# A change to a kernel

A Trainium2 kernel in raw Bass. Each change is traced through the code before it is run; then its result is given, and at the end why.

## The inputs

From the reference program:

~~~python
kernel_name = 'mk_flamingo_gated_d4_seqx_r4_ddd3a8'
~~~

The reference program's inputs, by name, type and shape:

~~~text
x: float32 [4, 512, 256]
ctx_512: float32 [4, 64, 128]
g_xattn: float32 [4]
g_ffn: float32 [4]
L0_xattn_Wk: float32 [256, 256]
L0_xattn_bk: float32 [256]
L0_xattn_Wq: float32 [256, 256]
L0_xattn_bq: float32 [256]
L0_xattn_Wv: float32 [256, 256]
L0_xattn_bv: float32 [256]
L0_xattn_Wck: float32 [128, 256]
L0_xattn_bck: float32 [256]
L0_xattn_Wcq: float32 [256, 256]
L0_xattn_bcq: float32 [256]
L0_xattn_Wcv: float32 [128, 256]
L0_xattn_bcv: float32 [256]
L0_xattn_Wp: float32 [256, 256]
L0_xattn_bp: float32 [256]
L0_ffn_W_fc: float32 [1024, 256]
L0_ffn_b_fc: float32 [1024]
L0_ffn_A_fc: float32 [16, 256]
L0_ffn_B_fc: float32 [1024, 16]
L0_ffn_W_proj: float32 [256, 1024]
L0_ffn_b_proj: float32 [256]
L0_ffn_A_proj: float32 [16, 1024]
L0_ffn_B_proj: float32 [256, 16]
L1_xattn_Wq: float32 [256, 256]
L1_xattn_Wkv: float32 [512, 128]
L1_xattn_Wo: float32 [256, 256]
L1_ffn_W_in: float32 [256, 1024]
L1_ffn_b_in: float32 [1024]
L1_ffn_W_out: float32 [1024, 256]
L1_ffn_b_out: float32 [256]
L2_xattn_Wq: float32 [256, 256]
L2_xattn_bq: float32 [256]
L2_xattn_Wk: float32 [128, 256]
L2_xattn_bk: float32 [256]
L2_xattn_Wv: float32 [128, 256]
L2_xattn_bv: float32 [256]
L2_ffn_w_g: float32 [256, 8]
L2_ffn_c_fc: float32 [8, 256, 1024]
L2_ffn_c_proj: float32 [8, 1024, 256]
L3_xattn_ln1_g: float32 [256]
L3_xattn_ln1_b: float32 [256]
L3_xattn_ln2_g: float32 [256]
L3_xattn_ln2_b: float32 [256]
L3_xattn_a1_wq: float32 [16, 256, 32]
L3_xattn_a1_wk: float32 [16, 256, 32]
L3_xattn_a1_wv: float32 [16, 256, 32]
L3_xattn_a1_li1_w: float32 [512, 256]
L3_xattn_a1_li1_b: float32 [256]
L3_xattn_a1_lnx_g: float32 [256]
L3_xattn_a1_lnx_b: float32 [256]
L3_xattn_a1_lny_g: float32 [256]
L3_xattn_a1_lny_b: float32 [256]
L3_xattn_a1_ln3_g: float32 [256]
L3_xattn_a1_ln3_b: float32 [256]
L3_xattn_a1_li2_w: float32 [256, 1024]
L3_xattn_a1_li2_b: float32 [1024]
L3_xattn_a1_li3_w: float32 [1024, 256]
L3_xattn_a1_li3_b: float32 [256]
L3_xattn_a2_wq: float32 [16, 256, 32]
L3_xattn_a2_wk: float32 [16, 128, 32]
L3_xattn_a2_wv: float32 [16, 128, 32]
L3_xattn_a2_li1_w: float32 [512, 256]
L3_xattn_a2_li1_b: float32 [256]
L3_xattn_a2_lnx_g: float32 [256]
L3_xattn_a2_lnx_b: float32 [256]
L3_xattn_a2_lny_g: float32 [128]
L3_xattn_a2_lny_b: float32 [128]
L3_xattn_a2_ln3_g: float32 [256]
L3_xattn_a2_ln3_b: float32 [256]
L3_xattn_a2_li2_w: float32 [256, 1024]
L3_xattn_a2_li2_b: float32 [1024]
L3_xattn_a2_li3_w: float32 [1024, 256]
L3_xattn_a2_li3_b: float32 [256]
L3_ffn_gate_w: float32 [16, 256]
L3_ffn_gate_bias: float32 [16]
L3_ffn_gate_proj: float32 [16, 352, 256]
L3_ffn_up_proj: float32 [16, 352, 256]
L3_ffn_down_proj: float32 [16, 256, 352]
L3_ffn_shared_gate_w: float32 [704, 256]
L3_ffn_shared_up_w: float32 [704, 256]
L3_ffn_shared_down_w: float32 [256, 704]
~~~

## The kernel

This version passes the check below. Parts that the changes do not touch are left out, as marked.

~~~python
import concourse.bass as bass
from concourse import mybir
from contextlib import ExitStack
F32 = mybir.dt.float32
U32 = mybir.dt.uint32
BF16 = mybir.dt.bfloat16
ALU = mybir.AluOpType
ACT = mybir.ActivationFunctionType
AX, AXY = mybir.AxisListType.X, mybir.AxisListType.XY
RMAX = bass.bass_isa.ReduceOp.max
P = 128
B, T, C = 4, 512, 256
QT = T // P
# ... lines 14 to 19 left out
D0, D3 = 16, 32
SLOT = 32
G = H * SLOT // P
# ... lines 23 to 56 left out
def program(nc, x_in, ctxT_in, ctx_in, gates_in, packs_in, lora_in, rows_in, e2_in, e3_in,
            slots2, yslots2, slots3, yslots3, out):
    ctx = ExitStack()
    with ctx:
        def sems(stage, names):
            return dict(**{n: ctx.enter_context(nc.semaphore(f"{stage}_{n}")) for n in names.split()})
        LAY, at = {}, 0
# ... lines 64 to 73 left out
        arena = ctx.enter_context(nc.sbuf_tensor("arena", [P, at], F32))
        slot_of3 = ctx.enter_context(nc.sbuf_tensor("slot_of3", [P, TOPK3 * NT], U32))
        weight_row3 = ctx.enter_context(nc.sbuf_tensor("weight_row3", [P, NB3], U32))
        batch_row3 = ctx.enter_context(nc.sbuf_tensor("batch_row3", [P, 3], U32))
        batch_u = ctx.enter_context(nc.sbuf_tensor("batch_u", [P, NB3], U32))
        lane_u = ctx.enter_context(nc.sbuf_tensor("lane_u", [P, 1], U32))
        row_of2 = ctx.enter_context(nc.sbuf_tensor("row_of2", [P, 2 * NT], U32))
        spare_u = ctx.enter_context(nc.sbuf_tensor("spare_u", [P, 2 * NT], U32))
        slot_of2 = ctx.enter_context(nc.sbuf_tensor("slot_of2", [P, 2 * NT], U32))
# ... lines 83 to 85 left out
        def region(name, off=0, n=None):
            a, size = LAY[name]
            n = size - off if n is None else n
            assert off + n <= at - a
            return arena[:, a + off:a + off + n]
        def view(name, pattern, start=0, cols=None, **k):
            return region(name, start, cols).rearrange(pattern, **k)
        PS = ctx.enter_context(nc.psum_tensor("PS", [P, 8, 512], F32))
# ... lines 94 to 96 left out
        ident = region("ident")
# ... lines 98 to 105 left out
        qT = view("qT", "p (k n) -> p k n", n=T)
        kT = view("kT", "p (k n) -> p k n", n=T)
        hT = arena[:, LAY["qT"][0]:LAY["qT"][0] + FC * T].rearrange("p (k n) -> p k n", n=T)
# ... lines 109 to 112 left out
        turned2 = region("rows", L3ROWS, 4 * 256)
        xn_of = [xn, view("rows", "p (t c) -> p t c", L3ROWS + 4 * C, QT * C, c=C)]
        row = {n: region("rows", i * C, C) for i, n in enumerate(ROWS)}
        gbias = region("rows", len(ROWS) * C, E3)
        def pack_views(names, start, name):
            off = start
            res = {}
            for pk in names:
# ... lines 121 to 124 left out
                res[pk] = dict(**d)
# ... lines 126 to 133 left out
        def kv_views(name, off, d):
# ... lines 135 to 138 left out
            vb = both[:, :, T:w].rearrange("p b (r e) -> p b r e", r=H // 2)
            off += B * w
            mine = region(name, off, w)
            keys, vals = mine[:, 0:T].rearrange("p (c n) -> p c n", c=nch), mine[:, T:w]
            return dict(k=kb, v=vb, d=d, nch=nch, heads=heads, both=both, mine=mine, keys=keys, vals=vals), off + w
# ... lines 144 to 150 stand in the diff
        assert o1 + KC * T + 768 <= 10368
        ctxdup = region("ctx", 0, B * 2 * TC).rearrange("p (b j n) -> p b j n", b=B, j=2)
        ctxT = region("ctx", B * 2 * TC, B * TC)
        so = [0]
        def scratch(n):
            so[0] += n
            assert so[0] <= LAY["small"][1], so[0]
            return small[:, so[0] - n:so[0]]
        stats = scratch(QT * 6)
        mv = scratch(QT * 2)
        rstd = scratch(QT)
        varp = scratch(QT)
        nmax = scratch(64)
        rsum = scratch(64)
        rrec = scratch(64)
        amax = scratch(16)
        mhalf = scratch(4)
        em = scratch(2)
# ... lines 169 to 174 stand in the diff
        cround = scratch(1)
        wcomb = scratch(NT * NX3)
        aw = scratch(3 * 16)
        ax = scratch(16)
        mv3 = mv.rearrange("p (t k) -> p t k", k=2)
        ld = sems("ld", "zeroed x ctx small w0a w0f w1a w1f w2a w3a w3b w3g stored ctx3 rows")
# ... lines 181 to 185 left out
        class Chain:
            def __init__(self, eng, sem, base=0, it=None, per=0):
                self.eng, self.sem, self.base, self.it, self.per, self.n = eng, sem, base, it, per, 0
            def value(self, n):
                return self.base + (n if self.it is None else self.it * self.per + n)
# ... lines 191 to 198 left out
            def close(self):
                assert self.it is None or self.n == self.per, f"{self.sem}: {self.n} steps, {self.per} said"
# ... lines 201 to 207 left out
        def dve_norm(ch, it, src, dst, n=QT, first=0):
# ... lines 209 to 220 left out
        def pool_norm(pool, it, n=QT):
# ... lines 222 to 264 left out
        def dve_context(v, s, kv, bk, bv, tmp, ch):
            for c in range(kv["nch"]):
                v.wait_ge(s["kv_psum"], c + 1)
                src = PS[:, c, 0:B * TC].rearrange("p (b n) -> p b n", b=B)
                for x in range(kv["heads"]):
                    dst, mask = kv["k"][:, c, :, x, :], (group16, group32)[kv["d"] // 32][:, x:x + 1]
                    if bk is not None:
# ... lines 272 to 275 left out
            for b in range(B):
                v.wait_ge(s["kv_psum"], kv["nch"] + b + 1)
                src = PS[:, 4 + b, 0:H * kv["d"]]
                if bv is not None:
# ... lines 280 to 283 left out
                for j in range(2):
                    nc.vector.tensor_scalar(
                        vb[:, :, j, :], src.rearrange("p (r j e) -> p r j e", j=2, e=kv["d"])[:, :, j, :],
                        half[:, j:j + 1], None, ALU.mult).then_inc(s["kv_ready"], 1)
        half = region("in64")
        def kv_count(kv):
            return kv["nch"] * kv["heads"] + B * 2
        STEPS = [(g, t) for g in range(G) for t in range(QT)]
        NS = len(STEPS) * 4
        SELF_SEMS = ("proj_psum proj_act proj_dve scores nmax probs pT_psum pT_act pT_dve rrec av raw")
        def widths(t, causal):
            return (list(range(t + 1)), (t + 1) * P) if causal else (list(range(t, QT)), T)
        def span(kt, causal):
            return (kt * P, T) if causal else (0, (kt + 1) * P)
        def turned(kt, causal):
            lo, hi = span(kt, causal)
            n = (hi - lo) // P
            home = turned2 if n == 2 and causal else BYLEN[n]
            return home.rearrange("p (h q) -> p h q", h=4)
        def per_chunk(cfg):
            return SLOT // cfg["d"]
        def chunk_of(cfg, g):
# ... lines 306 to 315 stand in the diff
            c, rest = divmod(h, P // cfg["d"])
            return (c * QT + t) * (P // cfg["d"]) + rest
        def sums_of(cfg, c):
            n = QT * 4 * per_chunk(cfg)
            return slice(c * n, (c + 1) * n)
        def ring_of(cfg):
            ring, at_step = [], []
            for g, t in STEPS:
                mine = []
                for i, kt in enumerate(widths(t, cfg["causal"])[0]):
                    masked = not cfg["causal"] and kt == t
                    mine.append((len(ring), "d" if masked or i % 2 == 0 else "a", kt))
                    ring.append(mine[-1][1])
                c, p = chunk_of(cfg, g)
                out = None
                if t == QT - 1 and p == per_chunk(cfg) - 1:
                    out = (len(ring), c)
                    ring.append("d")
                at_step.append((mine, out))
            return ring, at_step
        def upto(e, ring, r):
            return ring[:r + 1].count(e)
        def outs_of(cfg):
            return [out_[0] for _, out_ in ring_of(cfg)[1] if out_ is not None]
# ... lines 340 to 348 stand in the diff
            ring = ring_of(cfg)[0]
            return dict(proj_psum=len(projections(cfg)), proj_act=sum(by_engine(cfg, "a")),
                        proj_dve=sum(by_engine(cfg, "d")), scores=NS, nmax=NS, probs=NS, pT_psum=len(ring),
                        pT_act=ring.count("a"), pT_dve=ring.count("d"), rrec=cfg["nch"], av=cfg["nch"],
                        raw=cfg["nch"])
        def tally(cfg, it, name, n):
            base = B * counts(cfg["after"])[name] if cfg["after"] else 0
            return it * counts(cfg)[name] + (base + n)
        def pe_project(pe, s, it, cfg, first, last):
            todo = projections(cfg)
            on_a, on_d = by_engine(cfg, "a"), by_engine(cfg, "d")
            nv, nk = H * cfg["d"], cfg["nq"] * P
            for i, (what, c) in list(enumerate(todo))[first:last]:
                if i >= 2:
                    if on_a[i - 2]:
                        pe.wait_ge(s["proj_act"], tally(cfg, it, "proj_act", sum(on_a[:i - 1])))
                    if on_d[i - 2]:
                        pe.wait_ge(s["proj_dve"], tally(cfg, it, "proj_dve", sum(on_d[:i - 1])))
                for k in range(KC):
                    if what == "v":
                        ins = nc.tensor.matmul(PS[:, 6 + i % 2, 0:nv], cfg["xkv"][:, k, c * P:(c + 1) * P],
                                               cfg["wv"][:, k * nv:(k + 1) * nv], start=k == 0, stop=k == KC - 1)
                    else:
                        w = cfg["w" + what][:, k * nk + c * P:k * nk + (c + 1) * P]
                        src = cfg["xq"] if what == "q" else cfg["xkv"]
                        ins = nc.tensor.matmul(PS[:, 6 + i % 2, :], w, src[:, k, :], start=k == 0, stop=k == KC - 1)
# ... lines 375 to 382 stand in the diff
                    if ring[r - 3] == "a":
# ... lines 384 to 389 stand in the diff
                    kts, w = widths(t, cfg["causal"])
# ... lines 391 to 399 stand in the diff
                    if cfg["causal"]:
# ... lines 401 to 410 stand in the diff
                    for r, e, kt in mine:
                        free_bank(r)
                        for hh in range(4):
# ... lines 414 to 444 stand in the diff
                    PS[:, 4 + r % 3, :].rearrange("p (h q) -> p h q", h=4))
        def act_project(act, s, it, cfg):
            for i, (what, c) in enumerate(projections(cfg)):
                if "a" in cfg["evac"][what]:
                    act.wait_ge(s["proj_psum"], tally(cfg, it, "proj_psum", i + 1))
                    cfg["act_" + what](c, 6 + i % 2).then_inc(s["proj_act"], 1)
        def act_self(act, s, it, cfg):
            ring, at_step = ring_of(cfg)
            def exp(n, hh):
                g, t = STEPS[n]
                w = widths(t, cfg["causal"])[1]
                m = n * 4 + hh
                act.wait_ge(s["nmax"], tally(cfg, it, "nmax", m + 1))
                if m >= 6:
                    act.wait_ge(s["pT_psum"], tally(cfg, it, "pT_psum", at_step[(m - 6) // 4][0][-1][0] + 1))
                col = sum_col(cfg, t, head_of(cfg, g, hh)[2])
                nc.scalar.activation(PRB[m % 6][:, 0:w], PS[:, hh, 0:w], ACT.Exp, bias=nmax[:, m:m + 1],
                                     accum_out=rsum[:, col:col + 1]).then_inc(s["probs"], 1)
            def turn(n, first, count):
                t = STEPS[n][1]
                mine = [x for x in at_step[n][0] if x[1] == "a"]
                for r, _, kt in mine[first:first + count]:
                    act.wait_ge(s["pT_psum"], tally(cfg, it, "pT_psum", r + 1))
                    to, of = turn_copy(cfg, r, kt, t)
                    nc.scalar.activation(to, of, ACT.Copy).then_inc(s["pT_act"], 1)
            for n in range(len(STEPS) + 1):
                for half in range(2):
                    if n < len(STEPS):
                        exp(n, 2 * half)
# ... lines 474 to 486 stand in the diff
            ring, at_step = ring_of(cfg)
            def top(n, hh):
                w = widths(STEPS[n][1], cfg["causal"])[1]
                m = n * 4 + hh
                v.wait_ge(s["scores"], tally(cfg, it, "scores", m + 1))
                nc.vector.tensor_reduce(nmax[:, m:m + 1], PS[:, hh, 0:w], AX, ALU.max, negate=True
                                        ).then_inc(s["nmax"], 1)
            def turn(n, first, count):
                t = STEPS[n][1]
                mine = [x for x in at_step[n][0] if x[1] == "d"]
                for r, _, kt in mine[first:first + count]:
                    v.wait_ge(s["pT_psum"], tally(cfg, it, "pT_psum", r + 1))
                    to, of = turn_copy(cfg, r, kt, t)
                    if not cfg["causal"] and kt == t:
                        ins = nc.vector.tensor_tensor(to, of, region("later").unsqueeze(1).to_broadcast([P, 4, P]),
                                                      ALU.mult)
                    else:
                        ins = nc.vector.tensor_copy(to, of)
                    ins.then_inc(s["pT_dve"], 1)
            for n in range(len(STEPS) + 1):
                if n < len(STEPS):
                    top(n, 0)
                    top(n, 1)
                if n >= 1:
                    turn(n - 1, 0, 1)
# ... lines 512 to 517 stand in the diff
                        between(n)
                    out_ = at_step[n - 1][1]
                    if out_ is not None:
                        r, c = out_
                        v.wait_ge(s["probs"], tally(cfg, it, "probs", n * 4))
                        if c >= 1:
                            v.wait_ge(s["pT_psum"], tally(cfg, it, "pT_psum", outs_of(cfg)[c - 1] + 1))
                        share = rrec[:, sums_of(cfg, c)]
                        ch.link(nc.vector.reciprocal(share, rsum[:, sums_of(cfg, c)]))
# ... lines 527 to 532 stand in the diff
                                                ).then_inc(s["pT_dve"], 1)
        CROSS_SEMS = "mine q_psum q scores shifted probs pT_psum pT folded shares av share_psum share y"
        def shares_of(c):
            return region(("yT", "xn")[c // 2], c % 2 * T, T)
        def share_of(c):
            return region("Pr", c * T, T)
        def av_bank(kv, c):
            return 2 + c if kv["nch"] == 2 else (6, 7, 4, 5)[c]
        def pT_of(kv, r):
            c, rest = divmod(r, P // (2 * kv["d"]))
            half, slot = divmod(rest, kv["heads"] // 2)
            return region(("PT", "y")[half], (c * kv["heads"] // 2 + slot) * T, T)
        def keys_of(kv, b, rows, c):
            if b is None:
                return kv["keys"][rows, c, :]
            return kv["k"][rows, c, b].rearrange("p h n -> p (h n)")
        def values_of(kv, b, cols):
            return kv["vals"][:, cols] if b is None else kv["v"][:, b].rearrange("p r e -> p (r e)")[:, cols]
# ... lines 551 to 558 left out
        def pe_cross_scores(pe, s, it, cfg, b, t):
# ... lines 560 to 565 left out
            for c in range(kv["nch"]):
                for half in range(2):
                    rows = slice(64 * half, 64 * half + 64)
                    ins = nc.tensor.matmul(PS[:, 2 * (t % 2) + half, c * per:(c + 1) * per],
                                           cfg["q"][rows, c, t * P:(t + 1) * P], keys_of(kv, b, rows, c),
                                           start=True, stop=True)
            ins.then_inc(s["scores"], 1)
        def pe_cross_turns(pe, s, it, cfg, b):
            for t in range(QT):
# ... lines 575 to 577 left out
                for r in range(H // 2):
                    ins = nc.tensor.transpose(PS[:, 4 + r // 4, (r % 4) * P:(r % 4 + 1) * P],
                                              region("Pr", (t % 2) * 1024 + r * P, P), ident)
                    if r % 4 == 3:
                        ins.then_inc(s["pT_psum"], 1)
                if t + 2 < QT:
                    pe_cross_scores(pe, s, it, cfg, b, t + 2)
        def pe_cross_values(pe, s, it, cfg, b):
# ... lines 586 to 589 left out
            pairs, rows = P // (2 * d), 2 * d
            for c in range(nch):
                for i in range(pairs):
                    r = c * pairs + i
                    ins = nc.tensor.matmul(PS[rows * i:rows * (i + 1), av_bank(kv, c), :],
                                           values_of(kv, b, slice(r * rows, (r + 1) * rows)),
                                           pT_of(kv, r), start=True, stop=True)
                ins.then_inc(s["av"], n4)
                if c == 0:
                    pe.wait_ge(s["shares"], it * 4 + 4)
# ... lines 600 to 611 left out
        def act_cross_probs(act, s, it):
# ... lines 613 to 617 left out
            for t in range(QT):
                if t + 1 < QT:
                    exp(t + 1)
                for i in range(2):
                    act.wait_ge(s["pT_psum"], (it * QT + t) * 2 + i + 1)
# ... lines 623 to 625 left out
        def act_cross_shares(act, s, it, cfg):
            n4 = 4 // cfg["kv"]["nch"]
            for c in range(cfg["kv"]["nch"]):
                act.wait_ge(s["share_psum"], it * 4 + (c + 1) * n4)
                nc.scalar.activation(share_of(c), PS[:, c, :], ACT.Copy).then_inc(s["share"], n4)
# ... lines 631 to 654 left out
        def dve_cross_shift(v, s, it, t, ch):
            v.wait_ge(s["scores"], it * QT + t + 1)
            if t >= 2:
                v.wait_ge(s["pT_psum"], (it * QT + t - 1) * 2)
# ... lines 659 to 666 left out
        def dve_cross_shares(v, s, it, cfg, ch, mine):
# ... lines 668 to 675 left out
            for c in range(nch):
                n = P // d
                of = rrec.rearrange("p (t h) -> p t h", t=QT)[:, :, c * n:(c + 1) * n]
                nc.vector.tensor_copy(shares_of(c).rearrange("p (t h e) -> p t h e", t=QT, e=d),
                                      of.unsqueeze(3).to_broadcast([P, QT, n, d])).then_inc(s["shares"], n4)
        def dve_cross_y(v, s, it, cfg, ch):
            kv = cfg["kv"]
            n4 = 4 // kv["nch"]
            for c in range(kv["nch"]):
                v.wait_ge(s["av"], it * 4 + (c + 1) * n4)
# ... lines 686 to 692 left out
        OUT_SEMS = "out_psum res"
        def pe_out(s, cfg, bank0=0):
# ... lines 695 to 701 left out
        def dve_join(v, s, it, b, gate, ch, biased=None):
# ... lines 703 to 711 left out
        def dve_residual(v, s, it, b, bank0, gate, bias, ch, src=None):
# ... lines 713 to 746 left out
        def act_gelu(act, s, it, cfg):
            for f in range(FC):
                act.wait_ge(s["h_psum"], it * FC + f + 1)
                nc.scalar.activation(hT[:, f, :], PS[:, f % 4, :], ACT.Gelu, bias=cfg["b1"][:, f:f + 1]).then_inc(s["h"], 1)
# ... lines 751 to 757 left out
        lora = arena[0:RANK, LAY["Pr"][0]:LAY["Pr"][0] + 2 * (FF + C)]
# ... lines 759 to 767 left out
        def dve_lora(v):
            v.wait_ge(sq["lora_psum"], 1)
            for j, w in enumerate((w0f["wfc"], w0f["wproj"])):
# ... lines 771 to 775 left out
        def plain_copy_act():
            nc.scalar.activation(xT[:, 0, :], PS[:, 6, :], ACT.Copy).then_inc(xf["xT_act"], 1)
# ... lines 778 to 781 left out
        def scaled_copies(g, bb, g2=None, b2=None):
            def a():
                ins = nc.scalar.activation(xT[:, 0, :], PS[:, 6, :], ACT.Identity, bias=bb[:, 0:1], scale=g[:, 0:1])
                if g2 is not None:
                    ins = nc.scalar.activation(xT2[:, 0, :], PS[:, 6, :], ACT.Identity, bias=b2[:, 0:1],
                                               scale=g2[:, 0:1])
                ins.then_inc(xf["xT_act"], 1)
            def d():
                ins = nc.vector.tensor_scalar(xT[:, 1, :], PS[:, 7, :], g[:, 1:2], bb[:, 1:2], ALU.mult, ALU.add)
                if g2 is not None:
# ... lines 792 to 796 left out
        V0 = region("V", 0, QT * H * SLOT).rearrange("p (t h x e) -> p t h x e", t=QT, h=H // 2, x=2)
        V3 = region("V", 0, QT * H * D3).rearrange("p (t c) -> p t c", t=QT)
# ... lines 799 to 802 left out
        def dve_biases(v, ch):
            v.wait_ge(cst["shifted"], 1)
            ch.link(nc.vector.tensor_copy(bqm[:, 4:8], PS[:, 3, 1:8:2]))
            nc.vector.tensor_scalar(bqm[:, 0:4:2], w0["bq"][:, 0:4:2], D0 ** -0.5, None, ALU.mult)
            nc.vector.tensor_scalar(bqm[:, 1:4:2], bqm[:, 4:6], D0 ** -0.5, None, ALU.mult)
            nc.vector.tensor_tensor(bk0, w0["bk"][:, 0:4:2], bqm[:, 6:8], ALU.add).then_inc(cst["masks"], 1)
        def q0_on_act(c, bank):
            for p in range(2):
# ... lines 811 to 818 stand in the diff
            for x in range(2):
                ins = nc.vector.tensor_tensor(V0[:, t, :, x, x * D0:(x + 1) * D0], of[:, :, x, :], bias[:, :, x, :],
                                              ALU.add)
# ... lines 822 to 837 stand in the diff
        c0f = dict(w1=w0f["wfc"], w2=w0f["wproj"], b1=w0f["bfc"],
                  copy_x_act=plain_copy_act, copy_x_dve=plain_copy_dve)
        c1c = dict(kv=kv1, norm=True, wq=w1["wq"], bq=None, scale=D0 ** -0.5, q=q1, q_on="da", adds=False,
                  copy_x_act=plain_copy_act, copy_x_dve=plain_copy_dve)
        c1o = dict(nch=2, wo=w1["wo"])
        s0k, s1k = sems("kv0", "kv_psum kv_ready"), sems("kv1", "kv_psum kv_ready")
        ss, sc_, so_, sf = (sems("self", SELF_SEMS), sems("cross", CROSS_SEMS), sems("outproj", OUT_SEMS),
# ... lines 845 to 849 left out
        STAGE = {n: i + 1 for i, n in enumerate("l01 l1ffn l2a route2 l2moe l3a route3".split())}
        sd = sems("l1ffn", "win_psum win_act win_dve amax amax_all scale xq_act xq h_psum h hq_act hq out_psum "
                           "used")
        w1f = W["w1f"]
        Hall = arena[:, LAY["kv"][0]:LAY["kv"][0] + FC * B * T].rearrange("p (f n) -> p f n", f=FC)
        assert FC * B * T <= LAY["kv"][1] + LAY["wa"][1]
# ... lines 856 to 858 left out
        def pe_l1ffn(pe):
# ... lines 860 to 862 left out
            for k in range(KC):
                for f in range(FC):
                    ins = nc.tensor.transpose(PS[:, 2 * k + f // 4, (f % 4) * P:(f % 4 + 1) * P],
                                              w1f["winT"][:, f * C + k * P:f * C + (k + 1) * P], ident)
# ... lines 867 to 889 left out
        def act_l1ffn(act):
            s = sd
            act.wait_ge(s["win_psum"], 1)
            nc.scalar.activation(win[:, 0:FF], PS[:, 0:2, :].rearrange("p a n -> p (a n)"), ACT.Copy
                                 ).then_inc(s["win_act"], 1)
            with act.Fori(0, B) as b:
                act.wait_ge(xf["xT_psum"], XT(b + J_D))
                nc.scalar.activation(XNT[:, 0, rows_of(b)], PS[:, 6, :], ACT.Copy).then_inc(xf["xT_act"], 1)
            act.wait_ge(s["scale"], 1)
            act.wait_ge(xf["xT_act"], J_D + B)
            act.wait_ge(xf["xT_dve"], J_D + B)
            with act.Fori(0, B) as b:
                for k in range(KC):
                    ins = nc.scalar.activation(XNT[:, k, rows_of(b)], XNT[:, k, rows_of(b)], ACT.Identity, bias=cround,
                                               scale=ax[:, 11:12])
# ... lines 905 to 910 left out
            act.wait_ge(s["scale"], 2)
            for b in range(B):
                for f in range(FC):
# ... lines 914 to 918 left out
                    nc.scalar.activation(hT[:, f, :], Hall[:, f, b * T:(b + 1) * T], ACT.Identity, bias=cround,
                                         scale=ax[:, 15:16]).then_inc(s["hq_act"], 1)
# ... lines 921 to 927 left out
        def dve_scale(v, i, ch):
# ... lines 929 to 933 left out
            nc.vector.reciprocal(ax[:, c + 3:c + 4], ax[:, c + 2:c + 3]).then_inc(sd["scale"], 1)
        def dve_l1ffn(v, base):
            s = sd
            v.memset(scratch(1), 0.0).then_inc(s["h"], 4)
# ... lines 938 to 989 left out
            v.memset(scratch(1), 0.0).then_inc(done, 1)
            return ch.after()
        s2 = sems("l2a", "kv_psum kv q_psum q vb scores shifted probs pT_psum pT heads")
# ... lines 993 to 997 left out
        def pe_l2a(pe):
# ... lines 999 to 1008 left out
            with pe.Fori(0, B) as b:
# ... lines 1010 to 1024 left out
                ins.then_inc(s["pT_psum"], 1)
# ... lines 1026 to 1032 left out
        def act_l2a(act):
            s = s2
            with act.Fori(0, B) as b:
# ... lines 1036 to 1039 left out
                act.wait_ge(s["pT_psum"], b + 1)
                nc.scalar.activation(pT2, PS[:, 1, 0:2 * P], ACT.Copy).then_inc(s["pT"], 1)
        def dve_l2a(v, base):
# ... lines 1043 to 1088 left out
            v.memset(scratch(1), 0.0).then_inc(done, 1)
# ... lines 1090 to 1125 left out
        def act_logits(act, cfg):
            for b in range(B):
# ... lines 1128 to 1130 left out
                nc.scalar.activation(cfg["xts"][b][:, 0, :], PS[:, (6, 2)[b % 2], :], ACT.Copy).then_inc(xf["xT_act"], 1)
# ... lines 1132 to 1177 left out
        def dve_route2(v, base):
# ... lines 1179 to 1240 left out
            for name, n in (("copied", 1), ("o_psum", 1)):
                V.memset(scratch(1), 0.0).then_inc(s[name], n)
            V.memset(scratch(1), 0.0).then_inc(done, 1)
            return ch.after()
        def dve_route3(v, base):
# ... lines 1246 to 1250 left out
            V.memset(scratch(1), 0.0).then_inc(s["extra"], 1)
# ... lines 1252 to 1332 left out
            V.memset(scratch(1), 0.0).then_inc(s["copied"], 3)
            V.memset(scratch(1), 0.0).then_inc(s["acc"], 4)
            V.memset(scratch(1), 0.0).then_inc(s["used"], 1)
            V.memset(scratch(1), 0.0).then_inc(done, 1)
# ... lines 1337 to 1371 left out
        def sp_moe2(sp):
# ... lines 1373 to 1378 left out
            def rows(e):
# ... lines 1380 to 1469 left out
        def dve_combine2(v):
# ... lines 1471 to 1482 left out
            v.memset(scratch(1), 0.0).then_inc(done, 1)
        def pool_scatter2(pool):
# ... lines 1485 to 1488 left out
            for k in range(2):
                for t in range(NT):
                    at_ = bass.IndirectOffsetOnAxis(ap=slot_of2[:, k * NT + t:k * NT + t + 1], axis=0)
                    nc.gpsimd.indirect_dma_start(out=slots2, out_offset=at_, in_=XN[:, t, :], in_offset=None
                                                 ).then_inc(s["scattered"], 16)
        def pool_moe2(pool):
# ... lines 1495 to 1503 left out
            for q in range(2):
                for k in range(2):
                    for t in range(q * NT // 2, (q + 1) * NT // 2):
                        at_ = bass.IndirectOffsetOnAxis(ap=row_of2[:, k * NT + t:k * NT + t + 1], axis=0)
# ... lines 1508 to 1567 left out
        def sp_moe3(sp):
            s = s3m
            def rows(j, i):
# ... lines 1571 to 1665 left out
        carrier3 = scratch(1)
        def pool_moe3(pool):
            s = s3m
            def weights(j, i):
# ... lines 1670 to 1672 left out
                at_ = bass.IndirectOffsetOnAxis(ap=batch_row3[:, i:i + 1], axis=0)
                nc.gpsimd.indirect_dma_start(out=wbuf3[i], out_offset=None, in_=e3_in.rearrange("e p n -> (e p) n"),
                                             in_offset=at_).then_inc(s[f"w{i}"], 16)
# ... lines 1676 to 1684 left out
            for k in range(TOPK3):
                for t in range(NT):
                    at_ = bass.IndirectOffsetOnAxis(ap=slot_of3[:, k * NT + t:k * NT + t + 1], axis=0)
                    nc.gpsimd.indirect_dma_start(out=slots3, out_offset=at_, in_=XN3[:, t, :], in_offset=None
# ... lines 1689 to 1697 left out
            for q in range(B):
                for k in range(TOPK3):
                    for t in range(q * QT, (q + 1) * QT):
                        at_ = bass.IndirectOffsetOnAxis(ap=slot_of3[:, k * NT + t:k * NT + t + 1], axis=0)
                        nc.gpsimd.indirect_dma_start(out=yk3[:, k, t, :], out_offset=None, in_=yslots3, in_offset=at_
                                                     ).then_inc(s[f"gathered{q}"], 16)
# ... lines 1704 to 1710 stand in the diff
        c3f = dict(w1=w3["li2"], w2=w3["li3"], b1=w3["bh"], copy_x_act=ca, copy_x_dve=cd)
        ca, cd = scaled_copies(w3b["xg"], w3b["xb"])
        c3c = dict(kv=kv3, norm=True, wq=w3b["wq"], bq=None, scale=D3 ** -0.5, q=qT, q_on="dada", adds=False,
                  copy_x_act=ca, copy_x_dve=cd)
        c3p = dict(nch=4, wo=w3b["li1"])
        ca, cd = scaled_copies(w3b["g3"], w3b["b3"])
        c3g = dict(w1=w3b["li2"], w2=w3b["li3"], b1=w3b["bh"], copy_x_act=ca, copy_x_dve=cd)
        ctok = region("ctx", 0, B * CC).rearrange("p (b c) -> p b c", b=B)
        ctx3 = xT.rearrange("p k n -> p (k n)")[:, 0:B * 2 * TC]
        def pe_context3(pe):
            pe.wait_ge(ld["w3b"], 16)
            pe.wait_ge(s3k["tok"], 1)
            for b in range(B):
                ins = nc.tensor.transpose(PS[:, 0, b * P:(b + 1) * P], xn[:, b, 0:CC], ident)
# ... lines 1725 to 1741 left out
        def dve_add(v, s, it, bank0, terms, bias, ch):
            ch.link(nc.vector.tensor_tensor(xo, terms[0], bias.unsqueeze(1).to_broadcast([P, QT, C]), ALU.add))
            for x in terms[1:]:
                ch.link(nc.vector.tensor_tensor(xo, xo, x, ALU.add))
            for i in range(2):
                v.wait_ge(s["out_psum"], it * 2 + i + 1)
                prod = PS[:, bank0 + i, :].rearrange("p (t c) -> p t c", t=2)
                tiles = slice(2 * i, 2 * i + 2)
# ... lines 1750 to 1752 left out
        def dve_l3a(v, base):
# ... lines 1754 to 1760 left out
            def batch_row(b, ch, last=False):
                nb, j = b * 6 + N_G, b * 4 + J_G
                v.wait_ge(xf["xT_psum"], XT(j))
                c3s["copy_x_dve"]()
                dve_project(v, ss, b, c3s)
                dve_self(v, ss, b, c3s, ch)
# ... lines 1767 to 1773 left out
                nc.vector.tensor_copy(kv3["mine"], kv3["both"][:, bass.ds(b, 1), :].rearrange("p b w -> p (b w)")
                                      ).then_inc(sc_["mine"], 1)
# ... lines 1776 to 1794 left out
            v.wait_ge(ld["rows"], 16)
# ... lines 1796 to 1803 left out
            v.memset(scratch(1), 0.0).then_inc(done, 1)
# ... lines 1805 to 1814 left out
        def _(sp):
# ... lines 1816 to 1818 left out
            sp.dma_start(region("rows", 0, L3ROWS), every[0:L3ROWS].partition_broadcast(P)).then_inc(ld["small"], 16)
# ... lines 1820 to 1833 left out
            sp.dma_start(region("rows", L3ROWS), every[L3ROWS:NROWS].partition_broadcast(P)).then_inc(ld["rows"], 16)
# ... lines 1835 to 1852 left out
        def _(pool):
# ... lines 1854 to 1860 left out
                return g.affine_select(out=out, in_=out, compare_op=op, fill=fill, base=base, pattern=pattern,
                                       channel_multiplier=mult)
            g.memset(ident, 0.0)
            g.memset(region("causal"), 0.0)
            g.memset(mhalf, -0.5)
# ... lines 1866 to 1871 stand in the diff
            g.iota(spare_u[:, :], pattern=[[P, 2 * NT]], base=S2, channel_multiplier=1)
            for name in ("ones", "later", "upto", "in16", "in64", "lower"):
                last = g.memset(region(name), 1.0)
            link(last)
            link(select(ident, [[-1, P]], ALU.not_equal, 1.0, 0, 1))
            link(select(region("causal"), [[-1, P]], ALU.is_ge, NEG, 0, 1))
            link(select(region("later"), [[-1, P]], ALU.is_gt, 0.0, 0, 1))
            link(select(region("upto"), [[1, P]], ALU.is_ge, 0.0, 0, -1))
# ... lines 1880 to 1882 left out
            g.tensor_copy(ident16[:, :], ident)
            g.tensor_copy(causal16[:, :], region("causal"))
# ... lines 1885 to 1898 left out
            def quantise_w1():
                pool.wait_ge(sq["w1scale"], 1)
                for i, w in enumerate((w1f["winT"], w1f["wout"])):
# ... lines 1902 to 1951 left out
        def _(pe):
# ... lines 1953 to 1967 left out
            def project(b, first, last):
                pe_project(pe, ss, b, c0s, first, last)
# ... lines 1970 to 1976 left out
            for a in range(0, B, 2):
                for b in (a, a + 1):
                    pe_x_here(pe, J01(0, b))
                    project(b, 0, first_q(c0s))
                    if b == a and a:
# ... lines 1982 to 1988 stand in the diff
                    for t in range(2):
                        pe_cross_scores(pe, sc_, X01(0, b), c0c, b, t)
                    pe_cross_turns(pe, sc_, X01(0, b), c0c, b)
                    if b == a:
# ... lines 1993 to 2034 left out
            nc.tensor.matmul(PS[:, 0, 0:2 * NT * E2], region("upto"), masks, start=True, stop=True)
            nc.tensor.matmul(PS[:, 1, 0:2 * NT * E2], ones, masks, start=True, stop=True
                             ).then_inc(s2m["rank_psum"], 1)
            pe.wait_ge(done, STAGE["route2"])
            pe_moe2(pe)
            pe_context3(pe)
            pe.wait_ge(ld["w3a"], 16)
# ... lines 2042 to 2048 stand in the diff
                pe_ffn(pe, sf, b * 2 + B, j + 1, c3f)
                pe_features(pe, j + 2)
                pe_cross_q(pe, sc_, b + 2 * B, c3c)
                pe.wait_ge(sc_["mine"], b + 1)
                for t in range(2):
# ... lines 2054 to 2062 left out
            nc.tensor.matmul(PS[:, 0, 0:NT * E3], region("upto"), chosen3, start=True, stop=True)
# ... lines 2064 to 2070 left out
        def _(act):
# ... lines 2072 to 2080 left out
            for a in range(0, B, 2):
                for b in (a, a + 1):
                    act_project(act, ss, b, c0s)
                    act_self(act, ss, b, c0s)
# ... lines 2085 to 2131 left out
        def _(v):
# ... lines 2133 to 2154 left out
                    ins = nc.vector.tensor_scalar(w, w, inv if op == "scale" else first, sc if op == "back" else second,
                                                  op0, op1)
# ... lines 2157 to 2236 left out
            v.memset(scratch(1), 0.0).then_inc(done, 1)
# ... lines 2238 to 2252 left out
def kernel(**inputs):
# ... lines 2254 to 2292 left out
    rows = [x0["bv"], x0["bcv"], x0["bp"], f0["b_proj"], f1["b_out"], x2["bv"], x3["ln1_g"], x3["ln1_b"],
# ... lines 2294 to 2318 left out
    scratch = [nc.dram_tensor(name, (n, C), F32, kind="Internal").ap()
# ... lines 2320 to 2326 left out
~~~

## The check

Each version is built for the chip and then run in the instruction-level simulator with its race detector on. The run must end, and the outputs must be finite and agree with the reference within bounds. A version can fail by a data race, a semaphore race, a deadlock, NaN or inf, wrong values, a read of memory that it has not written, or a refusal by the build. The simulator fills memory that was never written with NaN and refuses most reads of bytes that still belong to an earlier tile. The race detector takes semaphore waits and drains, with what follows from them, as order. Queue order serves between TensorE's matmuls and transposes, except in the row-tile case below; on another engine it does not order a compute instruction's write after an earlier compute instruction's read, whatever the distance. It also counts as data races, when nothing orders them, two engines on one PSUM bank and 32-partition quadrant, reads included; two matmuls from different row tiles of one tiling mode into one bank and quadrant; and two Pool instructions in which different Q7 cores both read or both write the same 16 partitions, the cores being counted from each operand's start partition. A wait on an engine's compute instruction covers its earlier compute instructions. Most reads of SBUF or PSUM bytes last written under another tensor's name are refused, padding included.

## Change 1, to the kernel above

~~~diff
--- before.py
+++ after.py
@@ -144,7 +144,7 @@
         kv0, o1 = kv_views("kv", 0, D0)
         kv1, o1 = kv_views("kv", o1, D0)
         kv3, o3 = kv_views("kv", KV3_OFF, D3)
-        assert LAY["kv"][0] + o3 <= at, (LAY["kv"][0] + o3, at)
+        assert LAY["kv"][0] + o3 + 4 * T <= at, (LAY["kv"][0] + o3, at)
         q1 = region("kv", o1, KC * T).rearrange("p (c n) -> p c n", c=KC)
         folds = [region("kv", o1 + KC * T, 512), region("kv", o1 + KC * T + 512, 256), region("kT", 2 * T, 512)]
         folds3 = [region("xT", 0, 512), region("xT", 512, 256), region("kT", 2 * T, 512)]
@@ -169,6 +169,7 @@
         parity = scratch(2)
         group16 = scratch(4)
         group32 = scratch(2)
+        nothing = scratch(1)
         bqm = scratch(8)
         bk0 = scratch(2)
         carrier = scratch(1)
@@ -306,10 +307,12 @@
             return g // per_chunk(cfg), g % per_chunk(cfg)
         def head_of(cfg, g, hh):
             c, turn = chunk_of(cfg, g)
+            strip = (0, 2, 1, 3)[hh]
+            rows = slice(64 * (strip // 2), 64 * (strip // 2) + 64)
             if per_chunk(cfg) == 1:
-                return c, c, 4 * c + hh
-            half = (hh % 2) ^ turn
-            return 2 * c + half, c, 8 * c + 4 * half + hh
+                return qT[rows, c, :], cfg["keys"][strip % 2][rows, c, :], 4 * c + strip
+            half = (strip % 2) ^ turn
+            return qT[rows, 2 * c + half, :], cfg["keys"][strip % 2][rows, c, :], 8 * c + 4 * half + strip
         def strip_of(cfg, h):
             return h * cfg["d"] % P // SLOT * SLOT
         def sum_col(cfg, t, h):
@@ -340,9 +343,11 @@
         def y_done(cfg, it, c):
             return tally(cfg, it, "pT_dve", upto("d", ring_of(cfg)[0], outs_of(cfg)[c]))
         def projections(cfg):
-            return [("k", c) for c in range(cfg["nq"])] + [("v", t) for t in range(QT)] + [("q", c) for c in range(cfg["nq"])]
+            return [(what, c) for what in "kq" for c in range(cfg["nq"])] + [("v", t) for t in range(QT)]
         def first_q(cfg):
-            return cfg["nq"] + QT
+            return cfg["nq"]
+        def first_v(cfg):
+            return 2 * cfg["nq"]
         def by_engine(cfg, e):
             return [e in cfg["evac"][what] for what, _ in projections(cfg)]
         def counts(cfg):
@@ -375,8 +380,8 @@
                 ins.then_inc(s["proj_psum"], 1)
         def pe_self(pe, s, it, cfg, ring_free=None):
             on_a, on_d = by_engine(cfg, "a"), by_engine(cfg, "d")
-            pe.wait_ge(s["proj_act"], tally(cfg, it, "proj_act", sum(on_a)))
-            pe.wait_ge(s["proj_dve"], tally(cfg, it, "proj_dve", sum(on_d)))
+            pe.wait_ge(s["proj_act"], tally(cfg, it, "proj_act", sum(on_a[:first_v(cfg)])))
+            pe.wait_ge(s["proj_dve"], tally(cfg, it, "proj_dve", sum(on_d[:first_v(cfg)])))
             ring, at_step = ring_of(cfg)
             def free_bank(r):
                 if r >= 3:
@@ -384,6 +389,33 @@
                         pe.wait_ge(s["pT_act"], tally(cfg, it, "pT_act", upto("a", ring, r - 3)))
                     else:
                         pe.wait_ge(s["pT_dve"], tally(cfg, it, "pT_dve", upto("d", ring, r - 3)))
+            def values(m):
+                g = STEPS[m][0]
+                mine, out_ = at_step[m]
+                last = mine[-1][0]
+                pe.wait_ge(s["pT_act"], tally(cfg, it, "pT_act", upto("a", ring, last)))
+                pe.wait_ge(s["pT_dve"], tally(cfg, it, "pT_dve", upto("d", ring, last)))
+                c, p = chunk_of(cfg, g)
+                if p == 0 and c >= 1:
+                    pe.wait_ge(s["raw"], tally(cfg, it, "raw", c))
+                order = range(QT) if cfg["causal"] else range(QT - 1, -1, -1)
+                for i, kt in enumerate(order):
+                    lo, hi = span(kt, cfg["causal"])
+                    for hh in range(4):
+                        h = head_of(cfg, g, hh)[2]
+                        at_ = strip_of(cfg, h)
+                        ins = nc.tensor.matmul(PS[at_:at_ + SLOT, 7, lo:hi], cfg["values"](kt, h),
+                                               turned(kt, cfg["causal"])[:, hh, :], start=p == 0 and i == 0,
+                                               stop=p == per_chunk(cfg) - 1 and i == QT - 1)
+                if out_ is not None:
+                    ins.then_inc(s["av"], 1)
+                    r, c = out_
+                    free_bank(r)
+                    pe.wait_ge(s["rrec"], tally(cfg, it, "rrec", c + 1))
+                    for t in range(QT):
+                        ins = nc.tensor.transpose(PS[:, 4 + r % 3, t * P:(t + 1) * P],
+                                                  cfg["shares"][:, t * P:(t + 1) * P], ident)
+                    ins.then_inc(s["pT_psum"], 1)
             for n in range(len(STEPS) + 1):
                 if n < len(STEPS):
                     g, t = STEPS[n]
@@ -391,9 +423,8 @@
                     for hh in range(4):
                         if n >= 1:
                             pe.wait_ge(s["probs"], tally(cfg, it, "probs", (n - 1) * 4 + hh + 1))
-                        rows = slice(SLOT * hh, SLOT * hh + SLOT)
-                        qc, kc, _ = head_of(cfg, g, hh)
-                        ins = nc.tensor.matmul(PS[:, hh, 0:w], qT[rows, qc, t * P:(t + 1) * P], kT[rows, kc, 0:w],
+                        q, k, _ = head_of(cfg, g, hh)
+                        ins = nc.tensor.matmul(PS[:, hh, 0:w], q[:, t * P:(t + 1) * P], k[:, 0:w],
                                                start=True, stop=not cfg["causal"])
                         if not cfg["causal"]:
                             ins.then_inc(s["scores"], 1)
@@ -401,10 +432,15 @@
                         for hh in range(4):
                             nc.tensor.matmul(PS[:, hh, t * P:w], ident16[:, :], causal16[:, :], start=False, stop=True
                                              ).then_inc(s["scores"], 1)
+                if n == 0:
+                    pe_project(pe, s, it, cfg, first_v(cfg), len(projections(cfg)))
+                if n == 1:
+                    pe.wait_ge(s["proj_dve"], tally(cfg, it, "proj_dve", sum(on_d)))
+                if n >= 2 and STEPS[n - 2][1] == QT - 1:
+                    values(n - 2)
                 if n >= 1:
                     m = n - 1
-                    g, t = STEPS[m]
-                    mine, out_ = at_step[m]
+                    mine = at_step[m][0]
                     pe.wait_ge(s["probs"], tally(cfg, it, "probs", m * 4 + 4))
                     if m == 0 and ring_free is not None:
                         ring_free()
@@ -414,31 +450,7 @@
                             ins = nc.tensor.transpose(PS[:, 4 + r % 3, hh * P:(hh + 1) * P],
                                                       PRB[(m * 4 + hh) % 6][:, kt * P:(kt + 1) * P], ident)
                         ins.then_inc(s["pT_psum"], 1)
-                    if t == QT - 1:
-                        last = mine[-1][0]
-                        pe.wait_ge(s["pT_act"], tally(cfg, it, "pT_act", upto("a", ring, last)))
-                        pe.wait_ge(s["pT_dve"], tally(cfg, it, "pT_dve", upto("d", ring, last)))
-                        c, p = chunk_of(cfg, g)
-                        if p == 0 and c >= 1:
-                            pe.wait_ge(s["raw"], tally(cfg, it, "raw", c))
-                        order = range(QT) if cfg["causal"] else range(QT - 1, -1, -1)
-                        for i, kt in enumerate(order):
-                            lo, hi = span(kt, cfg["causal"])
-                            for hh in range(4):
-                                h = head_of(cfg, g, hh)[2]
-                                at_ = strip_of(cfg, h)
-                                ins = nc.tensor.matmul(PS[at_:at_ + SLOT, 7, lo:hi], cfg["values"](kt, h),
-                                                       turned(kt, cfg["causal"])[:, hh, :], start=p == 0 and i == 0,
-                                                       stop=p == per_chunk(cfg) - 1 and i == QT - 1)
-                    if out_ is not None:
-                        ins.then_inc(s["av"], 1)
-                        r, c = out_
-                        free_bank(r)
-                        pe.wait_ge(s["rrec"], tally(cfg, it, "rrec", c + 1))
-                        for t in range(QT):
-                            ins = nc.tensor.transpose(PS[:, 4 + r % 3, t * P:(t + 1) * P],
-                                                      cfg["shares"][:, t * P:(t + 1) * P], ident)
-                        ins.then_inc(s["pT_psum"], 1)
+            values(len(STEPS) - 1)
         def turn_copy(cfg, r, kt, t):
             lo, _ = span(kt, cfg["causal"])
             return (turned(kt, cfg["causal"])[:, :, t * P - lo:(t + 1) * P - lo],
@@ -474,13 +486,14 @@
                         exp(n, 2 * half + 1)
                     if n >= 1:
                         turn(n - 1, half, 1)
-                if n >= 1 and at_step[n - 1][1] is not None:
-                    c = at_step[n - 1][1][1]
-                    act.wait_ge(s["av"], tally(cfg, it, "av", c + 1))
-                    nc.scalar.activation(qT[:, c, :], PS[:, 7, :], ACT.Copy).then_inc(s["raw"], 1)
-        def dve_project(v, s, it, cfg):
+                for m in ([n - 2] if n >= 2 else []) + ([n - 1] if n == len(STEPS) else []):
+                    if at_step[m][1] is not None:
+                        c = at_step[m][1][1]
+                        act.wait_ge(s["av"], tally(cfg, it, "av", c + 1))
+                        nc.scalar.activation(qT[:, c, :], PS[:, 7, :], ACT.Copy).then_inc(s["raw"], 1)
+        def dve_project(v, s, it, cfg, whats="kq"):
             for i, (what, c) in enumerate(projections(cfg)):
-                if "d" in cfg["evac"][what]:
+                if "d" in cfg["evac"][what] and what in whats:
                     v.wait_ge(s["proj_psum"], tally(cfg, it, "proj_psum", i + 1))
                     cfg["dve_" + what](c, 6 + i % 2).then_inc(s["proj_dve"], 1)
         def dve_self(v, s, it, cfg, ch, between=None):
@@ -512,6 +525,8 @@
                 if n < len(STEPS):
                     top(n, 2)
                     top(n, 3)
+                if n == 0:
+                    dve_project(v, s, it, cfg, "v")
                 if n >= 1:
                     turn(n - 1, 1, 3)
                     if between is not None:
@@ -527,6 +542,9 @@
                         nc.vector.tensor_copy(cfg["shares"].rearrange("p (n e) -> p n e", e=cfg["d"]),
                                               share.unsqueeze(2).to_broadcast([P, T // cfg["d"], cfg["d"]])
                                               ).then_inc(s["rrec"], 1)
+                for m in ([n - 2] if n >= 2 else []) + ([n - 1] if n == len(STEPS) else []):
+                    if at_step[m][1] is not None:
+                        r, c = at_step[m][1]
                         v.wait_ge(s["pT_psum"], tally(cfg, it, "pT_psum", r + 1))
                         v.wait_ge(s["raw"], tally(cfg, it, "raw", c + 1))
                         nc.vector.tensor_tensor(qT[:, c, :], qT[:, c, :], PS[:, 4 + r % 3, :], ALU.mult
@@ -811,8 +829,14 @@
                 ins = nc.scalar.activation(qT[:, 2 * c + p, :], PS[:, bank, :], ACT.Identity,
                                            bias=bqm[:, 2 * c + p:2 * c + p + 1], scale=em[:, p:p + 1])
             return ins
+        keys0 = [kT[:, 0:2, :], kT[:, 2:4, :]]
+        odd3 = arena[:, LAY["kv"][0] + o3:LAY["kv"][0] + o3 + 4 * T].rearrange("p (c n) -> p c n", c=4)
+        keys3 = [kT, odd3]
         def k0_on_dve(c, bank):
-            return nc.vector.tensor_scalar(kT[:, c, :], PS[:, bank, :], bk0[:, c:c + 1], None, ALU.add)
+            for x in range(2):
+                ins = nc.vector.tensor_scalar(keys0[x][:, c, :], PS[:, bank, :], bk0[:, c:c + 1], group32[:, x:x + 1],
+                                              ALU.add, ALU.mult)
+            return ins
         def v0_on_dve(t, bank):
             of = PS[:, bank, 0:C].rearrange("p (h x e) -> p h x e", x=2, e=D0)
             bias = row["b0v"].rearrange("p (h x e) -> p h x e", x=2, e=D0)
@@ -822,16 +846,19 @@
             return ins
         def value0(kt, h):
             return V0[:, kt, h // 2, h % 2, :]
-        def q3_on_dve(c, bank):
-            return nc.vector.tensor_scalar(qT[:, c, :], PS[:, bank, :], D3 ** -0.5, None, ALU.mult)
+        def q3_on_act(c, bank):
+            return nc.scalar.activation(qT[:, c, :], PS[:, bank, :], ACT.Copy, scale=D3 ** -0.5)
         def k3_on_act(c, bank):
-            return nc.scalar.activation(kT[:, c, :], PS[:, bank, :], ACT.Copy)
+            return nc.scalar.activation(keys3[0][:, c, :], PS[:, bank, :], ACT.Identity, bias=nothing,
+                                        scale=group32[:, 0:1])
+        def k3_on_dve(c, bank):
+            return nc.vector.tensor_scalar(keys3[1][:, c, :], PS[:, bank, :], group32[:, 1:2], None, ALU.mult)
         def v3_on_dve(t, bank):
             return nc.vector.tensor_copy(V3[:, t, :], PS[:, bank, :])
         def value3(kt, h):
             return V3[:, kt, h * D3:(h + 1) * D3]
         c0s = dict(after=None, nq=2, nch=2, d=D0, causal=True, wq=wq0, wk=wk0, wv=w0["wv"], xq=xT, xkv=xT,
-                   evac=dict(q="a", k="d", v="d"), act_q=q0_on_act, dve_k=k0_on_dve,
+                   evac=dict(q="a", k="d", v="d"), keys=keys0, act_q=q0_on_act, dve_k=k0_on_dve,
                    dve_v=v0_on_dve, values=value0, shares=region("spare", 0, T), copy_x_act=plain_copy_act, copy_x_dve=plain_copy_dve)
         c0c = dict(kv=kv0, norm=False, wq=w0["wcq"], bq=w0["bcq"], scale=D0 ** -0.5, q=kT, q_on="dd", adds=True)
         c0o = dict(nch=2, wo=w0["wp"])
@@ -1704,7 +1731,8 @@
         s3k = sems("kv3", "tok xT_psum xT kv_psum kv_ready")
         ca, cd = scaled_copies(w3["xg"], w3["xb"], w3["yg"], w3["yb"])
         c3s = dict(after=c0s, nq=4, nch=4, d=D3, causal=False, wq=w3["wq"], wk=w3["wk"], wv=w3["wv"], xq=xT, xkv=xT2,
-                   evac=dict(q="d", k="a", v="d"), dve_q=q3_on_dve, act_k=k3_on_act, dve_v=v3_on_dve,
+                   evac=dict(q="a", k="ad", v="d"), act_q=q3_on_act, act_k=k3_on_act,
+                   dve_k=k3_on_dve, dve_v=v3_on_dve, keys=keys3,
                    values=value3, shares=region("xT", 0, T), copy_x_act=ca, copy_x_dve=cd)
         c3o = dict(nch=4, wo=w3["li1"])
         ca, cd = scaled_copies(w3["g3"], w3["b3"])
@@ -1866,6 +1894,7 @@
             g.memset(zeros[:, :], 0.0)
             g.memset(region("shift"), 0.0)
             g.memset(cround, ROUND)
+            g.memset(nothing, 0.0)
             g.memset(region("V"), 0.0)
             g.iota(batch_u[:, :], pattern=[[1, NB3]], base=0, channel_multiplier=0)
             g.iota(lane_u[:, :], pattern=[[0, 1]], base=0, channel_multiplier=1)
@@ -1982,7 +2011,7 @@
                         out(1, a - 1, c1o)
                     elif b > a:
                         out(0, a, c0o)
-                    project(b, first_q(c0s), len(projections(c0s)))
+                    project(b, first_q(c0s), first_v(c0s))
                     pe_self(pe, ss, b, c0s, lambda: pe.wait_ge(so_["res"], (R01(0, a) if b == a else R01(0, b)) * 2))
                     pe.wait_ge(ss["pT_dve"], y_done(c0s, b, 1))
                     pe_cross_q(pe, sc_, X01(0, b), c0c)
@@ -2042,7 +2071,7 @@
             with pe.Fori(0, B) as b:
                 j = b * 4 + J_G
                 pe_features(pe, j)
-                pe_project(pe, ss, b, c3s, 0, len(projections(c3s)))
+                pe_project(pe, ss, b, c3s, 0, first_v(c3s))
                 pe_self(pe, ss, b, c3s)
                 pe.wait_ge(ss["pT_dve"], y_done(c3s, b, 3))
                 pe_out(so_, c3o)
~~~

### Trace

1. The diff, hunk by hunk.
 - The `kv3` assert grows by `4 * T`, for `odd3` in the arena.
 - `nothing = scratch(1)` is added; Pool clears it with `g.memset(nothing, 0.0)`.
 - `head_of` returns 64-row operand views of `qT` and `cfg["keys"]`; hh is mapped to strip (0, 2, 1, 3).
 - `projections` becomes k, q, v; `first_q` shrinks to nq and `first_v` is new (PSUM banks 6 and 7).
 - `pe_self`: the first waits cover only k and q. The v projection is issued at n=0 and waited for at n=1. `values(m)` runs one step later (bank 7, ring banks 4 to 6, semaphores av, rrec, pT_psum).
 - `act_self`: the `raw` copy moves one step later.
 - `dve_project` gets `whats`, and the v part runs in `dve_self` at n=0.
 - `dve_self`: the product with the shares (pT_dve) moves one step later.
 - Key evacuation goes into two masked copies: `keys0` in kT, `keys3` in kT and `odd3`. q3 moves to ACT.
 - Callers pass `first_v`.

2. Key masks. `k0_on_dve` writes kT chunks 0:2 and 2:4, each scaled by a column of `group32`. The 64-row product then holds two heads' rows, one of them zeroed by the mask. For hh=1, strip=2, so rows 64 to 127 and keys[0]; for hh=2, strip=1, so rows 0 to 63 and keys[1]. The head number uses strip, and `sum_col` and `strip_of` use the same number, so the sums and values agree. The mask values themselves are set in lines left out.

3. Does `folds[2]`, at kT offset 2T, collide with `keys0[1]`? The fold's writers are in lines left out. Printed lines have PE wait on `shares` before later cross work, and a key projection follows on PE's queue. No fault is shown.

4. New operands. `nothing` has a Pool memset in the constants; `k3_on_act` uses a [P,1] bias and scale, legal on ACT. `group32[:, x:x + 1]` as an SBUF scalar beside a PSUM tensor input is legal on DVE. `odd3` is written by `k3_on_dve` for all four chunks before `scores` reads it, because PE waits for the proj_dve count through `first_v`. For c3s these sums are 8 on ACT (k and q) and 4 on DVE (k).

5. The v projection at n=0. For c0s nq=2, so v has i=4..7 in banks 6,7,6,7. i=4 waits for i=2's ACT evacuation, i=6 for i=4's DVE evacuation. DVE reaches `dve_project(v, s, it, cfg, "v")` after top(0,0..3), whose scores precede the v matmuls on PE. No cycle. At n=1 PE waits for proj_dve `sum(on_d)` = 2+4 = 6 per iteration before any ring transpose, so bank 6 is free for r=2 and bank 7 for the first values. The placement of xT2 is in lines left out.

6. Ring order on PE, c0s. Causal steps have 1, 2, 3, 4 entries for t=0..3, so 10 per g. per_chunk = 32/16 = 2, so the first out entry comes after g=1, at m=7, with R=20 and ring[20]="d". Step 7 holds r=16 d, 17 a, 18 d, 19 a; step 8 (t=0) holds r=21 d; step 9 (t=1) holds r=22 d, 23 a. PE at n=9 issues scores(9), then `values(7)` with the share transposes as r=20, then the transposes of step 8 as r=21. The pT_psum order still equals the ring order.

7. Ring order on DVE. Is the same order kept for pT_dve? Counts of d: per g 1+1+2+2 = 6, so 12 before r=20, and `upto("d", ring, 20)` = 13, `upto("d", ring, 21)` = 14. DVE at n=9 runs top(9,0), top(9,1), `turn(n - 1, 0, 1)` = turn of step 8 (r=21), top(9,2), top(9,3), and only then the new loop `for m in ([n - 2] ...)` with m=7, the product reading `PS[:, 4 + r % 3, :]` for r=20. So r=21 takes pT_dve to 13 and r=20's product takes it to 14. The two are exchanged relative to the ring.

8. Who relies on 13 meaning r=20? `free_bank(23)`: r-3=20 is "d", so PE waits for pT_dve 13. Bank of 23 is 4+23%3 = 6; bank of 20 is 4+20%3 = 6. The wait is met by the copy of r=21, with the product out of bank 6 still to come.

9. Could another wait hold PE back until the product is done? PE at n=10 issues scores(10), waiting for probs of step 9. These need nmax of top(9,0..3), all of which precede the product on DVE. ACT at n=9 does exp(9,·) before its `raw` copy, so probs 40 does not imply raw. `values(8)` is not run at n=10, since STEPS[8] has t=0. r=22 waits through `free_bank(22)` on ring[19]="a", pT_act only. r=23 then waits for 13, met at r=21. No wait in this chain covers the product. A wait on DVE's r=21 covers earlier DVE instructions, not the later product. So the transposes of r=23 write bank 6, all four quadrants, unordered against DVE's read of it. The Trainium skill's PSUM page says two engines on one bank and quadrant are not arbitrated.

10. Same place in layer 3. c3s has four entries per step, so R=16 after m=3; step 4 holds 17 d, 18 a, 19 d, 20 a. `free_bank(19)` is met by the copy of r=17, and DVE copies r=19 in `turn(n - 1, 1, 3)` before the product of r=16. The bank is then already overwritten: the product uses transposed probabilities in place of shares, so values would be wrong too. That comes much later than layer 0's step 9.

11. Deadlock in c0s around this spot? DVE's r=21 needs pT_psum 22, which PE gives at n=9 after rrec, sent by DVE at n=8. The product needs raw 1, from ACT after av at PE's n=9. All are reachable. The last step handles m=15 at n=16 after its own turns, with the right count.

12. Forecast. The late product exchanges its pT_dve increment with the next step's copy, and PE frees bank 6 on that earlier copy. The missing order exists on every schedule in the first batch's self-attention, before layer 3's wrong values. The race detector is expected to report PE's transposes against DVE's read of the shares bank.

Verdict before the run: it fails with a data race (chance of passing: 4 in 100).

### Result

The version failed with a data race.

~~~text
PsumBankConflict: PSUM bank conflict (core 0): DVE READ(PS) and the earlier PE WRITE(PS) both use PSUM bank 6, partitions 0-31, and nothing orders them: the earlier instruction is PE instruction #265 and engine DVE is only synchronized with PE instructions through #249.
Prior Instruction I-1795 :  PE Matmult out=[dt.float32@PS_set+3456:[[4096, 128], [1, 128]]] in=[dt.float32@arena_set+7696:[[50978, 128], [1, 128]], dt.float32@arena_set+23302:[[50978, 128], [1, 128]]] start_tensor_calc=True stop_tensor_calc=True is_transpose=True tile_size=(128, 128) tile_position=(0, 0)  update:S[self_pT_psum]++1
Current Instruction I-9827 : DVE TensorTensor wait:S[self_raw]>=1 out=[dt.float32@arena_set+10374:[[50978, 128], [1, 512]]] in=[dt.float32@arena_set+10374:[[50978, 128], [1, 512]], dt.float32@PS_set+3072:[[4096, 128], [1, 512]]] op=AluOpType.mult  update:S[self_pT_dve]++1
~~~

## Trying a fix

Steps 7 to 9 hold: PE #265, into bank 6, ends ring entry 23; I-9827 is entry 20's product. Step 10 miscounts: `widths` gives R=10, colliding at 13. Products must precede the next turns; `raw` must move too, or `nmax` waits close a cycle.

~~~diff
--- before.py
+++ after.py
@@ -480,5 +480,12 @@
                     to, of = turn_copy(cfg, r, kt, t)
                     nc.scalar.activation(to, of, ACT.Copy).then_inc(s["pT_act"], 1)
+            def raw_copy(m):
+                if at_step[m][1] is not None:
+                    c = at_step[m][1][1]
+                    act.wait_ge(s["av"], tally(cfg, it, "av", c + 1))
+                    nc.scalar.activation(qT[:, c, :], PS[:, 7, :], ACT.Copy).then_inc(s["raw"], 1)
             for n in range(len(STEPS) + 1):
+                if n >= 2:
+                    raw_copy(n - 2)
                 for half in range(2):
                     if n < len(STEPS):
@@ -487,9 +494,5 @@
                     if n >= 1:
                         turn(n - 1, half, 1)
-                for m in ([n - 2] if n >= 2 else []) + ([n - 1] if n == len(STEPS) else []):
-                    if at_step[m][1] is not None:
-                        c = at_step[m][1][1]
-                        act.wait_ge(s["av"], tally(cfg, it, "av", c + 1))
-                        nc.scalar.activation(qT[:, c, :], PS[:, 7, :], ACT.Copy).then_inc(s["raw"], 1)
+            raw_copy(len(STEPS) - 1)
         def dve_project(v, s, it, cfg, whats="kq"):
             for i, (what, c) in enumerate(projections(cfg)):
@@ -517,8 +520,17 @@
                         ins = nc.vector.tensor_copy(to, of)
                     ins.then_inc(s["pT_dve"], 1)
+            def product(m):
+                if at_step[m][1] is not None:
+                    r, c = at_step[m][1]
+                    v.wait_ge(s["pT_psum"], tally(cfg, it, "pT_psum", r + 1))
+                    v.wait_ge(s["raw"], tally(cfg, it, "raw", c + 1))
+                    nc.vector.tensor_tensor(qT[:, c, :], qT[:, c, :], PS[:, 4 + r % 3, :], ALU.mult
+                                            ).then_inc(s["pT_dve"], 1)
             for n in range(len(STEPS) + 1):
                 if n < len(STEPS):
                     top(n, 0)
                     top(n, 1)
+                if n >= 2:
+                    product(n - 2)
                 if n >= 1:
                     turn(n - 1, 0, 1)
@@ -543,11 +555,5 @@
                                               share.unsqueeze(2).to_broadcast([P, T // cfg["d"], cfg["d"]])
                                               ).then_inc(s["rrec"], 1)
-                for m in ([n - 2] if n >= 2 else []) + ([n - 1] if n == len(STEPS) else []):
-                    if at_step[m][1] is not None:
-                        r, c = at_step[m][1]
-                        v.wait_ge(s["pT_psum"], tally(cfg, it, "pT_psum", r + 1))
-                        v.wait_ge(s["raw"], tally(cfg, it, "raw", c + 1))
-                        nc.vector.tensor_tensor(qT[:, c, :], qT[:, c, :], PS[:, 4 + r % 3, :], ALU.mult
-                                                ).then_inc(s["pT_dve"], 1)
+            product(len(STEPS) - 1)
         CROSS_SEMS = "mine q_psum q scores shifted probs pT_psum pT folded shares av share_psum share y"
         def shares_of(c):
~~~

Each product now increments `pT_dve` in ring order, so count 13 means entry 20 and `free_bank(23)` covers its read. ACT copies `raw` before the new step's `exp`, needing only PE's `values(n - 2)`, whose inputs come from earlier iterations, so no cycle is seen. Totals are unchanged. The remaining risk is a fault this race hid: the placement of `odd3` and reuse of `keys0[1]` beside `folds` rest on left-out lines. Chance of passing: 70 in 100.

The patched version failed with a data race.

~~~text
PsumBankConflict: PSUM bank conflict (core 0): Activation READ(PS) and the earlier DVE READ(PS) both use PSUM bank 6, partitions 0-31, and nothing orders them: the earlier instruction is DVE instruction #1375 and engine Activation is only synchronized with DVE instructions through #1374. Two engines may not access one 2048-byte PSUM bank within the same 32-partition quadrant at the same time, reads included and whether or not their bytes overlap (here partitions 0-127 on DVE and 0-127 on Activation): the bank is one single-ported RAM per partition and the hardware does not arbitrate. On trn2 the NEFF runs to completion and NRT reports TRAINIUM_NC_ERROR_TYPE_PSUM_COLLISION (NRT_EXEC_COMPLETED_WITH_ERR, code 1004), a colliding read can return corrupted data and a colliding Activation or DVE write is mostly dropped; measured for every pairing of a PE write, an Activation read or write and a DVE read or write in one block, clean across quadrants and across banks. Order the two with a semaphore wait, or put them on different banks. (neuron-cc's scheduler fences such pairs, in a pass conco
~~~

### A second try, on top of the first

The first fault is gone; another that it hid now shows. The message, cut before its instruction lines, sets an Activation read of bank 6 against DVE #1375. These are likely layer 3's first key evacuations. The change's `evac=dict(q="a", k="ad", v="d")` makes `act_project` and `dve_project` both read `PS[:, 6 + i % 2, :]` for each key chunk, each waiting only for `proj_psum` i + 1. PE's wait for both engines protects the bank's next write, not the two reads from each other. #1374 is then likely the last `copy_x_dve` instruction, known through PE. A repair can order the reads: ACT waits for DVE's `proj_dve` of that chunk. DVE needs only PE there, so no cycle arises. Other printed projections have one reader each; `exp` follows `nmax`.

~~~diff
--- before.py
+++ after.py
@@ -460,4 +460,6 @@
                 if "a" in cfg["evac"][what]:
                     act.wait_ge(s["proj_psum"], tally(cfg, it, "proj_psum", i + 1))
+                    if "d" in cfg["evac"][what]:
+                        act.wait_ge(s["proj_dve"], tally(cfg, it, "proj_dve", sum(by_engine(cfg, "d")[:i + 1])))
                     cfg["act_" + what](c, 6 + i % 2).then_inc(s["proj_act"], 1)
         def act_self(act, s, it, cfg):
~~~

ACT's read of each shared key bank now follows DVE's counted read, for all four chunks in banks 6 and 7. The counts are 1 to 4 above `tally`'s base of layer 0's totals; DVE's later increments follow them in order, so no semaphore race arises. `c0s` gains no wait. What remains open lies in left-out lines: `xT2` is now read by the v projection while `exp` writes, and `odd3` may share its columns with other data. Chance of passing: 70 in 100.

The patched version passed the check.

The pass bears out both causes: the product's place in ring order, and two readers of each key bank. It was not run on a chip. The patch cures both, giving up the overlap of ACT's and DVE's reads of one key chunk and, two steps after an output, of ACT's `exp` with `values(n - 2)`. The counts "1 to 4 above `tally`'s base" hold only for `it` = 0; each later iteration adds 8. Naming #1374 remains a guess.

## Why change 1 failed

The first deciding rule comes from the code's counts: a wait on `pT_dve` names a ring entry only while DVE increments in ring order. Before the change the product for m=7 ran at n=8, ahead of step 8's copy, so 13 meant r=20.

The second rule is that two engines may not read one PSUM bank and quadrant unordered. Before the change layer 3's keys had one reader, ACT; `k="ad"` added DVE.

By the Trainium skill's PSUM page both faults matter on a chip too: an overlap collides. PE may also overwrite the shares, and two colliding reads mostly return wrong data.

The trace in hindsight. The forecast was right, and for the real cause of the first message. Steps 7 to 9 decided it: the exchanged `pT_dve` increments, both entries in bank 6, and no other wait in PE's way.

Step 10 is false in "c3s has four entries per step, so R=16 after m=3". Non-causal `widths` gives 4, 3, 2, 1 entries, so R=10; step 4 holds r=11 d, 12 a, 13 d, 14 a, and `free_bank(13)` on bank 5 is met by r=11's copy. Its overwrite still follows, as DVE copies r=13 before the product (not run). The patched version lacks this fault, since the product comes first.

Step 4 counted 8 key and query evacuations on ACT and 4 on DVE, yet missed that four of each read the same banks; the second run showed that fault. Step 2 is false for layer 0 in "two heads' rows": with `D0` = 16, 64 rows hold four heads, two in each 32-row strip. Steps 2, 3 and 5 left masks, fold writers and xT2 to omitted lines; the pass shows no fault there.

To carry over. When a pipelining change delays one consumer of a shared PSUM ring, recount that engine's increments in its new program order against the index each `free_bank` wait assumes. Where a change gives a bank and quadrant a second reader on another engine, order the two reads as well.
